# A change to a kernel

A Trainium2 kernel in Tile for eight cores. Each change is traced through the code before it is run; then its result is given, and at the end why.

## The inputs

From the reference program:

~~~python
kernel_name = 'mk_decoder_postln_d1_seqx_r4_14c534'
~~~

The reference program's inputs, by name, type and shape, before any split over the cores:

~~~text
x: bfloat16 [4, 512, 256]
ctx_1024: bfloat16 [4, 512, 256]
L0_attn_Wq: bfloat16 [256, 128]
L0_attn_Wk: bfloat16 [256, 128]
L0_attn_Wg1: bfloat16 [256, 16]
L0_attn_Wg2: bfloat16 [16, 128]
L0_attn_Wv: bfloat16 [256, 256]
L0_attn_Wg: bfloat16 [256, 256]
L0_attn_bg: bfloat16 [256]
L0_attn_Wo: bfloat16 [256, 256]
L0_xattn_W_q: bfloat16 [256, 256]
L0_xattn_W_k: bfloat16 [256, 256]
L0_xattn_W_v: bfloat16 [256, 256]
L0_xattn_W_o: bfloat16 [256, 256]
L0_xattn_b_o: bfloat16 [256]
L0_ffn_W_r: bfloat16 [256, 256]
L0_ffn_W_k: bfloat16 [256, 256]
L0_ffn_W_v: bfloat16 [256, 256]
L0_ffn_mu_r: bfloat16 [256]
L0_ffn_mu_k: bfloat16 [256]
~~~

## The kernel

This version passes the check below. Parts that the changes do not touch are left out, as marked.

~~~python
import numpy as np
import concourse.bass as bass
import concourse.tile as tile
from concourse import mybir
from concourse.libnrt import PhysicalAddress, get_dma_mask_from_physical, logical_to_physical_core_id
BF = mybir.dt.bfloat16
F32 = mybir.dt.float32
ACTF = mybir.ActivationFunctionType
ALU = mybir.AluOpType
AX = mybir.AxisListType
GROUPS = [list(range(8))]
def input_shard_spec():
    b = (("core_a", "core_b"), None, None)
    return {"x": b, "ctx_1024": b}
def _consts():
    p = np.arange(128)
    ident = np.eye(128)
    ones = np.ones((128, 128))
    ones128 = np.full((128, 128), 1.0 / 128.0)
    later = (p[:, None] > p[None, :]).astype(np.float64)
    ind = (p[:, None] // 8 == np.arange(16)[None, :]).astype(np.float64)
    bd = (p[:, None] // 8 == np.arange(256)[None, :] // 16).astype(np.float64)
    return np.concatenate([ident, ones, ones128, later, ind, bd], axis=1)
def _np_bf16(a):
    import ml_dtypes
    return np.ascontiguousarray(a).astype(ml_dtypes.bfloat16)
def kernel(tc: tile.TileContext, ins: dict, outs: list) -> None:
    nc = tc.nc
    out = outs[0]
    cst_d = nc.inline_tensor(_np_bf16(_consts()), name="cst_tab")
    qm = (np.arange(128)[:, None] // 16 == np.arange(8)[None, :]).astype(np.float64)
    qmask_d = nc.inline_tensor(_np_bf16(np.repeat(qm[:, :, None], 128, axis=2)), name="qmask_tab")
    core = np.zeros((8, 128, 1))
    core[1::2] = 1.0
    core_d = nc.inline_tensor(core.astype(np.float32), name="core_tab")
    from contextlib import ExitStack
    V, A, G = nc.vector, nc.scalar, nc.gpsimd
    mm = nc.tensor.matmul
    with ExitStack() as es:
        sb = es.enter_context(tc.sbuf_pool(name="sb", bufs=1))
        ps2 = es.enter_context(tc.psum_pool(name="ps2", bufs=2))
        ps = es.enter_context(tc.psum_pool(name="ps", bufs=3))
        psa = es.enter_context(tc.psum_pool(name="psa", bufs=1))
        def S(shape, dt, name):
            return sb.tile(shape, dt, name=name)
        def P2(shape, name, dt=F32):
            return ps2.tile(shape, dt, name=name, tag="big")
        def P1(shape, name, dt=F32):
            return ps.tile(shape, dt, name=name, tag="one")
        def PA(shape, name, dt=F32):
            return psa.tile(shape, dt, name=name, tag="av")
        es.enter_context(tc.manual_schedule())
        todo = []
        def at(t, fn, *a):
            todo.append((t, len(todo), fn, a))
        epsc = S([128, 1], F32, "epsc")
        eps8 = S([128, 1], F32, "eps8")
        c40 = S([128, 1], F32, "c40")
        zero = S([128, 128], BF, "zero")
# ... lines 60 to 66 stand in the diff
        V.memset(eps8[:], 8e-5)
        V.memset(c40[:], 40.0)
        V.memset(zero[:], 0.0)
        V.memset(recv[:], 0.0)
        x_d, c_d = ins["x"], ins["ctx_1024"]
        cst = S([128, 784], BF, "cst")
        xo = S([128, 2, 256], BF, "xo")
        xp = S([128, 2, 256], BF, "xp")
        ctx = S([128, 4, 256], BF, "ctx")
        flag = S([128, 1], F32, "flag")
        def wload(eng, name, cols, key):
            t = S([128, 2, cols], BF, name)
            eng.dma_start(out=t[:], in_=ins[key][:, :].rearrange("(n p) c -> p n c", p=128))
            return t
        def bload(eng, name, key):
            t = S([128, 256], BF, name)
            eng.dma_start(out=t[:], in_=ins[key][None, :].to_broadcast((128, 256)))
            return t
        wv = wload(nc.scalar, "wv", 256, "L0_attn_Wv")
        nc.scalar.dma_start(out=cst[:, 0:128], in_=cst_d[:, 0:128])
        nc.scalar.dma_start(out=wg1[:, :, 0:16], in_=ins["L0_attn_Wg1"][:, :].rearrange("(n p) c -> p n c", p=128))
        nc.scalar.dma_start(out=wg2[0:16, :], in_=ins["L0_attn_Wg2"][:, :])
        nc.scalar.preload_act_table_set("natural_log_exp_and_others")
        pid = nc.sync.partition_id()
        half = pid % 2
        nc.sync.dma_start(out=xo[:], in_=x_d[0, bass.ds(half * 256, 256), :].rearrange("(n p) c -> p n c", p=128))
        nc.sync.dma_start(out=xp[:], in_=x_d[0, 0:256, :].rearrange("(n p) c -> p n c", p=128))
        wk = wload(nc.sync, "wk", 128, "L0_attn_Wk")
        wq = wload(nc.sync, "wq", 128, "L0_attn_Wq")
        nc.sync.dma_start(out=flag[:], in_=core_d[bass.ds(pid, 1), :, :].rearrange("a p c -> p (a c)"))
        wg = wload(nc.sync, "wg", 256, "L0_attn_Wg")
        bg = bload(nc.sync, "bg", "L0_attn_bg")
        nc.sync.dma_start(out=ctx[:], in_=c_d[0].rearrange("(n p) c -> p n c", p=128))
        xwk = wload(nc.sync, "xwk", 256, "L0_xattn_W_k")
        xwv = wload(nc.sync, "xwv", 256, "L0_xattn_W_v")
        wo = wload(nc.sync, "wo", 256, "L0_attn_Wo")
        xwq = wload(nc.sync, "xwq", 256, "L0_xattn_W_q")
        bo = bload(nc.sync, "bo", "L0_xattn_b_o")
        xwo = wload(nc.sync, "xwo", 256, "L0_xattn_W_o")
        fwr = wload(nc.sync, "fwr", 256, "L0_ffn_W_r")
# ... lines 107 to 109 left out
        qmask = S([128, 8, 128], BF, "qmask")
        nc.gpsimd.dma_start(out=cst[:, 128:784], in_=cst_d[:, 128:784])
        with nc.allow_non_contiguous_dma(reason="256 two-byte values each"):
            nc.gpsimd.dma_start(out=mu[:, 0, :], in_=ins["L0_ffn_mu_r"].rearrange("(n p) -> p n", p=128))
            nc.gpsimd.dma_start(out=mu[:, 1, :], in_=ins["L0_ffn_mu_k"].rearrange("(n p) -> p n", p=128))
        nc.gpsimd.dma_start(out=qmask[:], in_=qmask_d[:, :, :])
        ident = cst[:, 0:128]
        ones = cst[:, 128:256]
# ... lines 118 to 120 left out
        bdm = cst[:, 528:784]
        va = S([128, 4, 16, 17], BF, "va")
        G.memset(va[:, :, :, 16:17], 1.0)
        def transpose(dst, src):
            nc.tensor.transpose(dst, src, ident)
        psum = {}
        def tsl(T):
            return slice(T * 128, (T + 1) * 128)
        def transposes(src, j, name):
            pt = psum[name] = P1([128, 2, 256], name, BF)
            for i in range(2):
                for c in range(2):
                    transpose(pt[:, c, i * 128 : (i + 1) * 128], src[:, j + i, c * 128 : (c + 1) * 128])
        wvc = S([128, 2, 256], BF, "wvc")
        wvm = S([128, 32], F32, "wvm")
        wvr = S([128, 2, 16, 16, 8], BF, "wvr")
        def head_means():
            V.tensor_reduce(wvm[:], wv[:].rearrange("p c (h v) -> p (c h) v", v=16), AX.X, ALU.add)
            V.tensor_scalar(wvm[:], wvm[:], 1.0 / 16.0, None, ALU.mult)
        def centre(c):
            V.tensor_tensor(
                wvc[:, c, :].rearrange("p (h v) -> p h v", v=16),
                wv[:, c, :].rearrange("p (h v) -> p h v", v=16),
                wvm[:, 16 * c : 16 * c + 16].unsqueeze(2).to_broadcast((128, 16, 16)),
                ALU.subtract,
            )
        def replicate(eng, c, b):
            eng.tensor_copy(
                out=wvr[:, c, 8 * b : 8 * b + 8],
                in_=wvc[:, c, :].rearrange("p (h v) -> p v h", v=16)[:, 8 * b : 8 * b + 8, :].unsqueeze(3).to_broadcast((128, 8, 16, 8)),
            )
        wg1T = S([128, 256], BF, "wg1T")
        wgg = S([128, 2, 128], BF, "wgg")
        def g1t():
            p = psum["g1"] = P1([128, 256], "g1p", BF)
            for c in range(2):
                transpose(p[:, c * 128 : (c + 1) * 128], wg1[:, c, :])
        def g12():
            p = psum["g12"] = P1([128, 2, 128], "ggp")
            for c in range(2):
                mm(p[:, c, :], lhsT=wg1T[:, c * 128 : (c + 1) * 128], rhs=wg2[:], start=True, stop=True)
        xoT = S([128, 2, 256], BF, "xoT")
        xpT = S([128, 2, 256], BF, "xpT")
        qkT = S([128, 2, 256], BF, "qkT")
        ga = S([128, 2, 128], F32, "ga")
# ... lines 166 to 182 stand in the diff
            G.memset(gz[:, :, 0:1], 0.0)
            G.tensor_copy(out=gz[:, :, 1:128], in_=g[:, 1, 1:128].unsqueeze(1).to_broadcast((128, 8, 127)))
        vrs = S([128, 2, 2, 8, 128], BF, "vrs")
        u = S([128, 2, 2, 8, 128], BF, "u")
        st = S([128, 2, 2, 8, 128], BF, "st")
        w = S([128, 2, 2, 8, 128], BF, "w")
        def values(name, T, b, j0=0, n=8):
            vr = psum[name] = P2([128, n, 128], name)
            for j in range(n):
                for c in range(2):
                    mm(vr[:, j, :], lhsT=wvr[:, c, 8 * b + j0 + j].rearrange("p h k -> p (h k)"), rhs=xoT[:, c, tsl(T)], start=c == 0, stop=c == 1)
        def vcopy(name, T, b):
            A.copy(out=vrs[:, T, b], in_=psum[name][:])
        def umul(eng, T, b, j0=0, n=8, name=None):
            src = psum[name][:] if name else vrs[:, T, b, j0 : j0 + n]
            eng.tensor_tensor(u[:, T, b, j0 : j0 + n], src, qkT[:, 0, tsl(T)].unsqueeze(1).to_broadcast((128, n, 128)), ALU.mult)
        def wmul(eng, T, b, j0=0, n=8):
            eng.tensor_tensor(w[:, T, b, j0 : j0 + n], st[:, T, b, j0 : j0 + n], qkT[:, 1, tsl(T)].unsqueeze(1).to_broadcast((128, n, 128)), ALU.mult)
        def scan(T, b, j, n=1):
            V.tensor_tensor_scan(
                st[:, T, b, j : j + n, :].rearrange("p j f -> p (j f)"),
                g[:, T, :] if n == 1 else gz[:, 0:n, :].rearrange("p j f -> p (j f)"),
                u[:, T, b, j : j + n, :].rearrange("p j f -> p (j f)"),
                0.0,
                ALU.mult,
                ALU.add,
            )
        def scans(T, b, j0, j1):
            for j in range(j0, j1):
                scan(T, b, j)
        at(2.6, head_means)
        at(3.5, centre, 0)
        at(3.5, g1t)
        at(3.9, lambda: V.tensor_copy(out=wg1T[:], in_=psum["g1"][:]))
        at(4.0, replicate, G, 0, 0)
        at(4.1, centre, 1)
        at(4.3, g12)
        at(4.45, replicate, V, 1, 0)
        at(4.5, transposes, xo, 0, "xoTp")
        at(5.0, lambda: V.tensor_copy(out=wgg[:], in_=psum["g12"][:]))
        at(5.0, replicate, G, 0, 1)
# ... lines 224 to 255 stand in the diff
        vt = S([128, 3, 256], BF, "vt")
        er = S([128, 3, 128], F32, "er")
        kt = S([128, 3, 128], BF, "kt")
        dec = S([128, 2, 128], F32, "dec")
        qd = S([128, 3, 128], BF, "qd")
        bds = S([128, 2, 256], BF, "bds")
        def tokens(name, w_, pool):
            p = psum[name] = pool([128, 3, 128], name)
            for i, (a, n) in enumerate(tm):
                for c in range(2):
                    mm(p[:, i, :], lhsT=(xoT, xpT)[a][:, c, tsl(n)], rhs=w_[:, c, :], start=c == 0, stop=c == 1)
        def tvalues(i):
            a, n = tm[i]
            p = psum["vp%d" % i] = P1([128, 256], "vp")
            for c in range(2):
                mm(p[:], lhsT=(xoT, xpT)[a][:, c, tsl(n)], rhs=wvc[:, c, :], start=c == 0, stop=c == 1)
        def tvcopy(i):
            p = psum["vp%d" % i]
            if tm[i][0]:
                A.activation(vt[:, i, :], p[:], ACTF.Copy, scale=flag[:])
            else:
                A.copy(out=vt[:, i, :], in_=p[:])
        def tgates_a():
            A.activation(gt[:], psum["kt"][:], ACTF.Abs)
            A.activation(gt[:], gt[:], ACTF.Exp, scale=-1.0)
            A.activation(gt[:], gt[:], ACTF.Ln, bias=1.0)
        def tgates_b():
            V.scalar_tensor_tensor(ltok[:], psum["kt"][:], 0.0, gt[:], ALU.min, ALU.subtract)
        def suffix():
            rp = psum["rp"] = P1([128, 3, 128], "rp")
            mm(rp[:, 0, :], lhsT=later, rhs=ltok[:, 0, :], start=True, stop=False)
            mm(rp[:, 0, :], lhsT=ones, rhs=ltok[:, 1, :], start=False, stop=True)
            mm(rp[:, 1, :], lhsT=later, rhs=ltok[:, 1, :], start=True, stop=True)
            mm(rp[:, 2, :], lhsT=later, rhs=ltok[:, 2, :], start=True, stop=True)
        def states():
            stp = psum["st"] = P1([128, 2, 256], "stp")
            mm(stp[:, 0, :], lhsT=kt[:, 0, :], rhs=vt[:, 0, :], start=True, stop=False)
            mm(stp[:, 0, :], lhsT=kt[:, 1, :], rhs=vt[:, 1, :], start=False, stop=True)
            mm(stp[:, 1, :], lhsT=kt[:, 2, :], rhs=vt[:, 2, :], start=True, stop=True)
        def decay(T):
            V.tensor_tensor_scan(dec[:, T, :], g[:, T, :], zero[:], 1.0, ALU.mult, ALU.add)
# ... lines 297 to 328 stand in the diff
        def gate_mm(T):
            zp = psum["z"] = P1([128, 256], "zp")
            for c in range(2):
                mm(zp[:], lhsT=xoT[:, c, tsl(T)], rhs=wg[:, c, :], start=c == 0, stop=False)
            mm(zp[:], lhsT=ones128, rhs=bg[:], start=False, stop=True)
        def gate_a(T):
            A.activation(zc[:, T, :], psum["z"][:], ACTF.Relu, bias=c40[:])
            A.activation(ez[:, T, :], zc[:, T, :], ACTF.Exp, scale=-1.0, bias=c40[:])
        def gate_b(T):
            A.activation(ez[:, T, :], ez[:, T, :], ACTF.Ln, bias=1.0)
# ... lines 339 to 352 stand in the diff
        qbds = S([128, 2, 2, 8, 128], BF, "qbds")
        mvs, rss = {}, {}
        def ln_stats(yp, name):
            st6 = S([128, 6], F32, name + "6")
            mvs[name] = S([128, 2], F32, name + "mv")
            V.bn_stats(out=st6[:], in_=yp)
            V.bn_aggr(out=mvs[name][:], in_=st6[:])
        def ln_rs(name):
            rs = rss[name] = S([128, 1], F32, name + "rs")
            A.activation(rs[:], mvs[name][:, 1:2], ACTF.Ln, bias=epsc[:])
            A.activation(rs[:], rs[:], ACTF.Exp, scale=-0.5)
        def ln_out(yp, name, dst):
            V.tensor_scalar(dst, yp, mvs[name][:, 0:1], rss[name][:], ALU.subtract, ALU.mult)
        def transpose_tile(src, name):
            pt = psum[name] = P1([128, 2, 128], name, BF)
            for c in range(2):
                transpose(pt[:, c, :], src[:, c * 128 : (c + 1) * 128])
        sqs = S([128, 2, 256], F32, "sqs")
        ss = S([128, 2, 16], F32, "ss")
        ogs = S([128, 2, 256], F32, "ogs")
        ogn = S([128, 2, 256], BF, "ogn")
        ogT = S([128, 2, 2, 128], BF, "ogT")
        x1T = S([128, 2, 2, 128], BF, "x1T")
        qs = S([128, 2, 2, 128], BF, "qs")
        def o_mm(T):
            op = psum["o%d" % T] = P1([128, 256], "op")
            opv = op[:].rearrange("p (h v) -> p h v", v=16)
            mm(op[:], lhsT=qd[:, T, :], rhs=bds[:, T, :], start=True, stop=False, skip_group_check=True)
            if T == 1:
                mm(op[:], lhsT=qd[:, 2, :], rhs=bds[:, 0, :], start=False, stop=False, skip_group_check=True)
            for b in range(2):
                for j in range(8):
                    mm(opv[:, :, 8 * b + j], lhsT=w[:, T, b, j, :], rhs=ind, start=False, stop=True, skip_group_check=True)
        def o_sq(T):
            op = psum["o%d" % T]
            A.activation(sqs[:, T, :], op[:], ACTF.Square)
        def o_sum(T):
            V.tensor_reduce(ss[:, T, :], sqs[:, T, :].rearrange("p (h v) -> p h v", v=16), AX.X, ALU.add)
            V.tensor_tensor(ogs[:, T, :], psum["o%d" % T][:], gate[:, T, :], ALU.mult)
        def o_rs(T):
            A.activation(ss[:, T, :], ss[:, T, :], ACTF.Ln, scale=1.0 / 16.0, bias=eps8[:])
            A.activation(ss[:, T, :], ss[:, T, :], ACTF.Exp, scale=-0.5)
        def o_norm(T):
            V.tensor_tensor(
                ogn[:, T, :].rearrange("p (h v) -> p h v", v=16),
                ogs[:, T, :].rearrange("p (h v) -> p h v", v=16),
                ss[:, T, :].unsqueeze(2).to_broadcast((128, 16, 16)),
                ALU.mult,
            )
        def y1_mm(T):
            yp = psum["y1%d" % T] = P1([128, 256], "y1")
            mm(yp[:], lhsT=ident, rhs=xo[:, T, :], start=True, stop=False)
            for c in range(2):
                mm(yp[:], lhsT=ogT[:, T, c, :], rhs=wo[:, c, :], start=False, stop=c == 1)
        def q_mm(T):
            qp = psum["q%d" % T] = P1([128, 2, 128], "qp")
            for d in range(2):
                for c in range(2):
                    mm(qp[:, d, :], lhsT=xwq[:, c, d * 128 : (d + 1) * 128], rhs=x1T[:, T, c, :], start=c == 0, stop=c == 1)
        def q_bd(T, d):
            V.tensor_tensor(qbds[:, T, d], qmask[:], qs[:, T, d, :].unsqueeze(1).to_broadcast((128, 8, 128)), ALU.mult)
        def evac(copy, dst, name):
            copy(out=dst, in_=psum[name][:])
        def tail(T, copy, times):
            n = "t%d" % T
            steps = [
                (o_mm, T),
                (o_sq, T),
                (o_sum, T),
                (o_rs, T),
                (o_norm, T),
                (transpose_tile, ogn[:, T, :], n + "og"),
                (evac, copy, ogT[:, T], n + "og"),
                (y1_mm, T),
                (lambda: ln_stats(psum["y1%d" % T][:], n + "l1"),),
                (ln_rs, n + "l1"),
                (lambda: ln_out(psum["y1%d" % T][:], n + "l1", x1s[:, T, :]),),
                (transpose_tile, x1s[:, T, :], n + "x1"),
                (evac, copy, x1T[:, T], n + "x1"),
                (q_mm, T),
                (evac, copy, qs[:, T], "q%d" % T),
                (q_bd, T, 0),
                (q_bd, T, 1),
            ]
# ... lines 437 to 451 stand in the diff
            p = psum["kc"] = P1([128, 512], "kcp")
            for c in range(2):
                mm(p[:], lhsT=xwk[:, c, d * 128 : (d + 1) * 128], rhs=ctxT[:, c, :], start=c == 0, stop=c == 1)
        def vc_mm(k):
            p = psum["vc%d" % k] = P1([128, 256], "vcp")
            for c in range(2):
                mm(p[:], lhsT=ctxT[:, c, k * 128 : (k + 1) * 128], rhs=xwv[:, c, :], start=c == 0, stop=c == 1)
# ... lines 459 to 473 stand in the diff
        wvT = S([128, 2, 256], BF, "wvT")
        fT = S([128, 2, 2, 256], BF, "fT")
        def mu_prep():
            G.tensor_copy(out=muf[:], in_=mu[:])
            G.tensor_scalar(omu[:], muf[:], -1.0, 1.0, ALU.mult, ALU.add)
        def f_tr(i, wf):
            pt = psum["f%d" % i] = P1([128, 2, 256], "fwt", BF)
            for d in range(2):
                for c in range(2):
                    transpose(pt[:, c, d * 128 : (d + 1) * 128], wf[:, d, c * 128 : (c + 1) * 128])
        def f_scale(i):
# ... lines 485 to 493 stand in the diff
                at(t + 0.7, f_scale, i)
        units = [(T, d, k) for T in (1, 0) for d in range(2) for k in range(4)]
        pts = {}
        def scores(n):
            T, d, k = units[n]
            scp = psum["s%d" % n] = P2([128, 8, 128], "scp")
            for hh in range(2):
                mm(scp[:, 4 * hh : 4 * hh + 4, :], lhsT=kcT[:, d, k * 128 : (k + 1) * 128], rhs=qbds[:, T, d, 4 * hh : 4 * hh + 4, :], start=True, stop=True)
        def expo(n):
            pts[n] = sb.tile([128, 8, 128], BF, name="pt", tag="pt", bufs=4)
            A.activation(pts[n][:], psum["s%d" % n][:], ACTF.Exp, scale=0.25)
        def av(n):
            T, d, k = units[n]
            if d + k == 0:
# ... lines 508 to 520 stand in the diff
        def a_norm(T):
            avp = psum["av%d" % T]
            V.reciprocal(rc[:, T, :], avp[:, :, 16])
            V.tensor_tensor(at_[:, T, :].rearrange("p (h v) -> p h v", v=16), avp[:, :, 0:16], rc[:, T, :].unsqueeze(2).to_broadcast((128, 16, 16)), ALU.mult)
        def y2_a(T):
            y2 = psum["y2%d" % T] = P1([128, 256], "y2")
            mm(y2[:], lhsT=ident, rhs=x1s[:, T, :], start=True, stop=False)
            mm(y2[:], lhsT=ones128, rhs=bo[:], start=False, stop=False)
        def y2_b(T):
            for c in range(2):
                mm(psum["y2%d" % T][:], lhsT=atT[:, T, c, :], rhs=xwo[:, c, :], start=False, stop=c == 1)
        def finish(T, times):
            n = "t%d" % T
            steps = [
                (a_norm, T),
                (transpose_tile, at_[:, T, :], n + "at"),
                (evac, V.tensor_copy, atT[:, T], n + "at"),
                (y2_a, T),
                (y2_b, T),
                (lambda: ln_stats(psum["y2%d" % T][:], n + "l2"),),
                (ln_rs, n + "l2"),
                (lambda: ln_out(psum["y2%d" % T][:], n + "l2", x2[:, T, :]),),
                (transpose_tile, x2[:, T, :], n + "x2"),
                (evac, V.tensor_copy, x2T[:, :, 1 + T * 128 : 129 + T * 128], n + "x2"),
            ]
# ... lines 546 to 585 stand in the diff
            V.tensor_tensor(y3[:, T, :], psum["fo%d" % T][:], er_[:, T, :], ALU.mult)
# ... lines 587 to 624 stand in the diff
        def send(arm, to, dst, src, sem):
            me = phys(arm, arm.logical % 8)
            pa = PhysicalAddress.from_phys(phys(arm, to), node_id=arm.node_id_4)
            cc.remote_dma(dst, src, remote_sem=sem, pid=pa.pnc, routing_id=pa.rid, dma_engine_mask=get_dma_mask_from_physical(me, phys(arm, to)))
        def incs(arm, senders, to):
            return sum(get_dma_mask_from_physical(phys(arm, r), phys(arm, to)).bit_count() for r in senders)
        ov = out[:, :, :].rearrange("b (h t p) c -> t p (b h) c", h=2, p=128)
        def exchange_last():
            G.tensor_copy(out=lastc[:], in_=x2T[:, :, 256])
            for arm in tc.SwitchCoreId([mybir.EngineType.Pool]):
                r = arm.logical % 8
                if r % 2 == 0:
                    send(arm, r + 1, recv[:], lastc[:], cc.sems[0])
                else:
                    cc.wait_inc(cc.sems[0], incs(arm, [r - 1], r), acquire=[recv[:]])
        def gather(T):
# ... lines 641 to 654 stand in the diff
~~~

## The check

Each version is built for the chip and then run in the instruction-level simulator with its race detector on. The run must end, and the outputs must be finite and agree with the reference within bounds. A version can fail by a data race, a semaphore race, a deadlock, NaN or inf, wrong values, a read of memory that it has not written, or a refusal by the build. The simulator fills memory that was never written with NaN and refuses most reads of bytes that still belong to an earlier tile. Tile gives a tile its slot at its first write; tiles of one tag take their slots in the order in which the code first writes them, while other ready work may be reordered; a deadlock over slots is found when the kernel is built.

## Change 1, to the kernel above

~~~diff
--- before.py
+++ after.py
@@ -60,7 +60,7 @@
         wg1 = S([128, 2, 128], BF, "wg1")
         wg2 = S([128, 128], BF, "wg2")
         recv = S([128, 2], BF, "recv")
-        every = S([128, 2, 8, 256], BF, "every")
+        every = [S([128, 8, 256], BF, f"every{T}") for T in range(2)]
         V.memset(wg1[:], 0.0)
         V.memset(wg2[:], 0.0)
         V.memset(epsc[:], 1e-5)
@@ -166,17 +166,19 @@
         lown = S([128, 2, 128], F32, "lown")
         g = S([128, 2, 128], F32, "g")
         gz = S([128, 8, 128], F32, "gz")
-        def lanes(name, w_):
-            p = psum[name] = P1([128, 256], name)
-            for c in range(2):
-                mm(p[:], lhsT=w_[:, c, :], rhs=xoT[:, c, :], start=c == 0, stop=c == 1)
+        def lanes(name, w_, T):
+            p = psum[name, T] = P1([128, 128], name)
+            for c in range(2):
+                mm(p[:], lhsT=w_[:, c, :], rhs=xoT[:, c, tsl(T)], start=c == 0, stop=c == 1)
+        def lcopy(name, i, T):
+            A.copy(out=qkT[:, i, tsl(T)], in_=psum[name, T][:])
         def gates_a(T):
-            A.activation(ga[:, T, :], psum["kg"][:, tsl(T)], ACTF.Abs)
+            A.activation(ga[:, T, :], psum["kg", T][:], ACTF.Abs)
             A.activation(ga[:, T, :], ga[:, T, :], ACTF.Exp, scale=-1.0)
         def gates_b(T):
             A.activation(ga[:, T, :], ga[:, T, :], ACTF.Ln, bias=1.0)
         def gates_c(T):
-            V.scalar_tensor_tensor(lown[:, T, :], psum["kg"][:, tsl(T)], 0.0, ga[:, T, :], ALU.min, ALU.subtract)
+            V.scalar_tensor_tensor(lown[:, T, :], psum["kg", T][:], 0.0, ga[:, T, :], ALU.min, ALU.subtract)
         def gates_d(T):
             A.activation(g[:, T, :], lown[:, T, :], ACTF.Exp, scale=1.0 / 16.0)
         def gates_rep():
@@ -224,32 +226,32 @@
         at(5.1, transposes, xp, 0, "xpTp")
         at(5.15, lambda: A.copy(out=xoT[:, :, 128:256], in_=psum["xoTp"][:, :, 128:256]))
         at(5.4, lambda: V.tensor_copy(out=xoT[:, :, 0:128], in_=psum["xoTp"][:, :, 0:128]))
-        at(5.5, lambda: A.copy(out=xpT[:], in_=psum["xpTp"][:]))
-        at(5.6, replicate, V, 1, 1)
-        at(5.7, lanes, "kg", wgg)
-        at(6.1, lanes, "k", wk)
-        at(6.3, gates_a, 1)
-        at(6.6, values, "vr10a", 1, 0, 0, 4)
-        at(6.9, lambda: A.copy(out=qkT[:, 0, :], in_=psum["k"][:]))
-        at(7.1, gates_b, 1)
-        at(7.4, gates_c, 1)
-        at(7.6, umul, V, 1, 0, 0, 4, "vr10a")
-        at(7.7, gates_d, 1)
-        at(8.1, values, "vr10b", 1, 0, 4, 4)
-        at(8.2, gates_rep)
-        at(8.3, scans, 1, 0, 0, 4)
-        at(9.7, umul, V, 1, 0, 4, 4, "vr10b")
-        at(10.6, scans, 1, 0, 4, 8)
-        at(9.0, values, "vr11", 1, 1)
-        at(10.4, vcopy, "vr11", 1, 1)
-        at(11.0, lanes, "q", wq)
-        at(11.6, lambda: A.copy(out=qkT[:, 1, :], in_=psum["q"][:]))
-        at(11.4, umul, G, 1, 1, 4, 4)
-        at(12.0, umul, V, 1, 1, 0, 4)
-        at(12.6, wmul, G, 1, 0)
-        at(13.0, scan, 1, 1, 0, 4)
-        at(14.5, scan, 1, 1, 4, 4)
-        at(16.2, wmul, V, 1, 1)
+        at(5.45, lambda: V.tensor_copy(out=xpT[:], in_=psum["xpTp"][:]))
+        at(5.6, lanes, "kg", wgg, 1)
+        at(5.7, lanes, "k", wk, 1)
+        at(5.8, replicate, V, 1, 1)
+        at(5.85, values, "vr10a", 1, 0, 0, 4)
+        at(5.9, gates_a, 1)
+        at(6.4, lcopy, "k", 0, 1)
+        at(6.5, gates_b, 1)
+        at(6.9, gates_c, 1)
+        at(7.0, umul, V, 1, 0, 0, 4, "vr10a")
+        at(7.1, gates_d, 1)
+        at(7.3, values, "vr10b", 1, 0, 4, 4)
+        at(7.5, gates_rep)
+        at(7.8, scans, 1, 0, 0, 4)
+        at(8.9, umul, V, 1, 0, 4, 4, "vr10b")
+        at(9.7, scans, 1, 0, 4, 8)
+        at(8.2, values, "vr11", 1, 1)
+        at(9.1, vcopy, "vr11", 1, 1)
+        at(10.0, lanes, "q", wq, 1)
+        at(10.6, lcopy, "q", 1, 1)
+        at(10.4, umul, G, 1, 1, 4, 4)
+        at(11.1, umul, V, 1, 1, 0, 4)
+        at(11.6, wmul, G, 1, 0)
+        at(12.0, scan, 1, 1, 0, 4)
+        at(14.0, scan, 1, 1, 4, 4)
+        at(15.5, wmul, V, 1, 1)
         tm = [(1, 0), (1, 1), (0, 0)]
         gt = S([128, 3, 128], F32, "gt")
         ltok = S([128, 3, 128], BF, "ltok")
@@ -297,32 +299,37 @@
         def qdecay():
             G.tensor_tensor(qd[:, 0:2, :], dec[:], qkT[:, 1, :].rearrange("p (t f) -> p t f", t=2), ALU.mult)
             G.tensor_scalar(qd[:, 2, :], qd[:, 1, :], dec[:, 0, 127:128], None, ALU.mult)
-        at(7.5, tokens, "kt", wgg, P1)
-        at(8.2, tgates_a)
-        at(9.65, tgates_b)
-        at(10.3, suffix)
-        at(10.8, tokens, "kp", wk, PA)
-        at(11.1, lambda: A.activation(er[:], psum["rp"][:], ACTF.Exp, scale=1.0 / 16.0))
+        at(6.9, tokens, "kt", wgg, P1)
+        at(7.6, tgates_a)
+        at(8.85, tgates_b)
+        at(9.2, suffix)
+        at(9.6, tokens, "kp", wk, PA)
+        at(10.2, lambda: A.activation(er[:], psum["rp"][:], ACTF.Exp, scale=1.0 / 16.0))
         for i in range(3):
-            at(11.3 + i * 0.3, tvalues, i)
-            at(11.9 + i * 0.4, tvcopy, i)
-        at(12.5, lambda: V.tensor_tensor(kt[:], psum["kp"][:], er[:], ALU.mult))
-        at(13.3, states)
-        at(14.3, lambda: V.tensor_tensor(bds[:], psum["st"][:], bdm.unsqueeze(1).to_broadcast((128, 2, 256)), ALU.mult))
-        at(12.9, gates_a, 0)
-        at(13.3, gates_b, 0)
-        at(13.7, gates_c, 0)
-        at(13.8, gates_d, 0)
-        at(14.2, decay, 1)
-        at(14.4, decay, 0)
-        at(14.7, qdecay)
-        at(13.0, values, "vr00", 0, 0)
-        at(14.1, vcopy, "vr00", 0, 0)
-        at(14.0, values, "vr01", 0, 1)
-        at(15.0, vcopy, "vr01", 0, 1)
-        at(15.8, umul, G, 0, 0, 0, 4)
-        at(16.9, umul, G, 0, 0, 4, 4)
-        at(18.0, umul, G, 0, 1)
+            at(10.3 + i * 0.3, tvalues, i)
+            at(10.8 + i * 0.4, tvcopy, i)
+        at(11.3, lambda: V.tensor_tensor(kt[:], psum["kp"][:], er[:], ALU.mult))
+        at(12.2, states)
+        at(13.2, lambda: V.tensor_tensor(bds[:], psum["st"][:], bdm.unsqueeze(1).to_broadcast((128, 2, 256)), ALU.mult))
+        at(11.3, lanes, "kg", wgg, 0)
+        at(11.4, lanes, "k", wk, 0)
+        at(11.5, lanes, "q", wq, 0)
+        at(11.9, gates_a, 0)
+        at(12.3, gates_b, 0)
+        at(12.35, lcopy, "k", 0, 0)
+        at(12.36, lcopy, "q", 1, 0)
+        at(12.7, gates_c, 0)
+        at(12.8, gates_d, 0)
+        at(13.2, decay, 1)
+        at(13.4, decay, 0)
+        at(13.7, qdecay)
+        at(12.3, values, "vr00", 0, 0)
+        at(14.3, vcopy, "vr00", 0, 0)
+        at(13.5, values, "vr01", 0, 1)
+        at(15.2, vcopy, "vr01", 0, 1)
+        at(15.2, umul, G, 0, 0, 0, 4)
+        at(16.3, umul, G, 0, 0, 4, 4)
+        at(17.4, umul, G, 0, 1)
         ez = S([128, 2, 256], F32, "ez")
         zc = S([128, 2, 256], F32, "zc")
         gate = S([128, 2, 256], F32, "gate")
@@ -339,14 +346,14 @@
             A.activation(ez[:, T, :], ez[:, T, :], ACTF.Exp, scale=-1.0)
         def gate_out(T):
             V.scalar_tensor_tensor(gate[:, T, :], zc[:, T, :], 40.0, ez[:, T, :], ALU.subtract, ALU.mult)
-        at(15.0, gate_mm, 1)
-        at(15.9, gate_a, 1)
-        at(16.8, gate_b, 1)
-        at(17.6, gate_out, 1)
-        at(19.7, gate_mm, 0)
-        at(20.2, gate_a, 0)
-        at(21.0, gate_b, 0)
-        at(24.3, gate_out, 0)
+        at(12.2, gate_mm, 1)
+        at(12.9, gate_a, 1)
+        at(13.7, gate_b, 1)
+        at(15.45, gate_out, 1)
+        at(18.9, gate_mm, 0)
+        at(21.0, gate_a, 0)
+        at(23.0, gate_b, 0)
+        at(24.5, gate_out, 0)
         x2 = S([128, 2, 256], BF, "x2")
         x2T = S([128, 2, 260], BF, "x2T")
         x1s = S([128, 2, 256], BF, "x1s")
@@ -437,15 +444,15 @@
             assert len(steps) == len(times)
             for t, (fn, *a) in zip(times, steps):
                 at(t, fn, *a)
-        tail(1, A.copy, [17.0, 17.6, 18.0, 18.5, 18.95, 19.5, 19.8, 20.2, 20.8, 21.5, 22.0, 22.6, 23.0, 23.4, 24.0, 24.4, 25.0])
-        at(16.95, scans, 0, 0, 0, 3)
-        at(19.3, scans, 0, 0, 3, 7)
-        at(21.25, scan, 0, 0, 7)
-        at(21.3, scan, 0, 1, 0)
-        at(21.35, wmul, G, 0, 0)
-        at(22.5, scans, 0, 1, 1, 7)
-        at(25.6, scan, 0, 1, 7)
-        at(25.9, wmul, V, 0, 1)
+        tail(1, A.copy, [16.1, 16.7, 17.1, 17.6, 18.0, 18.5, 18.8, 19.1, 19.8, 20.4, 20.9, 21.5, 21.9, 22.2, 22.8, 23.1, 23.7])
+        at(16.0, scans, 0, 0, 0, 3)
+        at(18.3, scans, 0, 0, 3, 7)
+        at(20.2, scan, 0, 0, 7)
+        at(20.25, scan, 0, 1, 0)
+        at(20.25, wmul, G, 0, 0)
+        at(21.3, scans, 0, 1, 1, 6)
+        at(24.3, scans, 0, 1, 6, 8)
+        at(24.4, wmul, V, 0, 1)
         ctxT = S([128, 2, 512], BF, "ctxT")
         kcT = S([128, 2, 512], BF, "kcT")
         def kc_mm(d):
@@ -459,15 +466,14 @@
         def vc_copy(k):
             A.copy(out=va[:, k, :, 0:16], in_=psum["vc%d" % k][:].rearrange("p (h v) -> p h v", v=16))
         for i, j in enumerate((0, 2)):
-            at(17.55 + i * 0.4, transposes, ctx, j, "ctxTp%d" % i)
-            at(17.9 + i * 0.9, lambda j=j, i=i: A.copy(out=ctxT[:, :, j * 128 : (j + 2) * 128], in_=psum["ctxTp%d" % i][:]))
+            at(14.6 + i * 0.1, transposes, ctx, j, "ctxTp%d" % i)
+            at(15.9 + i * 0.1, lambda j=j, i=i: A.copy(out=ctxT[:, :, j * 128 : (j + 2) * 128], in_=psum["ctxTp%d" % i][:]))
         for d in range(2):
-            at(20.7 + d * 1.1, kc_mm, d)
-            at(21.8 + d * 0.3, lambda d=d: A.copy(out=kcT[:, d, :], in_=psum["kc"][:]))
+            at((16.5, 17.5)[d], kc_mm, d)
+            at((17.2, 18.2)[d], lambda d=d: A.copy(out=kcT[:, d, :], in_=psum["kc"][:]))
         for k in range(4):
-            t = (22.7, 23.2, 24.3, 24.9)[k]
-            at(t, vc_mm, k)
-            at(t + 0.5, vc_copy, k)
+            at((17.9, 18.55, 19.4, 20.3)[k], vc_mm, k)
+            at((18.3, 19.2, 19.9, 20.5)[k], vc_copy, k)
         muf = S([128, 2, 2], F32, "muf")
         omu = S([128, 2, 2], F32, "omu")
         wmix = S([128, 2, 2, 2, 256], BF, "wmix")
@@ -485,9 +491,9 @@
             for c in range(2):
                 G.tensor_scalar(wmix[:, i, 0, c, :], fT[:, i, c, :], muf[:, i, c : c + 1], None, ALU.mult)
                 G.tensor_scalar(wmix[:, i, 1, c, :], fT[:, i, c, :], omu[:, i, c : c + 1], None, ALU.mult)
-        at(25.0, mu_prep)
+        at(24.0, mu_prep)
         for i, wf in ((0, fwr), (1, fwk), (2, fwv)):
-            t = (29.0, 31.0, 32.9)[i]
+            t = (28.0, 29.5, 31.0)[i]
             at(t, f_tr, i, wf)
             at(t + 0.3, evac, V.tensor_copy, fT[:, i] if i < 2 else wvT[:], "f%d" % i)
             if i < 2:
@@ -508,13 +514,98 @@
                 psum["av%d" % T] = PA([128, 16, 17], "av")
             for h in range(8):
                 mm(psum["av%d" % T][:, 8 * d + h, :], lhsT=pts[n][:, h, :], rhs=va[:, k, 8 * d + h, :], start=d + k + h == 0, stop=k == 3, skip_group_check=True)
-        E1, E0 = 26.1, 36.5
+        E1, E0 = 25.0, 34.5
         for n in range(16):
             t = E1 + 0.95 * n if n < 8 else E0 + 0.95 * (n - 8)
             at(t, expo, n)
             at(t - 0.9, scores, n)
             at(t + 0.95, av, n)
-        tail(0, V.tensor_copy, [26.6, 27.3, 27.6, 28.9, 29.2, 29.7, 30.0, 30.1, 30.8, 31.8, 32.2, 32.7, 33.0, 33.2, 33.8, 34.2, 34.9])
+        tail(0, V.tensor_copy, [25.7, 26.3, 26.6, 27.2, 27.6, 28.1, 28.4, 28.7, 29.3, 29.8, 30.3, 30.9, 31.2, 31.4, 32.0, 32.4, 33.0])
+        mbd = S([128, 2, 8, 16], BF, "mbd")
+        pq = S([128, 2, 512], BF, "pq")
+        nmax = S([128, 1], BF, "nmax")
+        safe_f = S([1, 1], F32, "safe_f")
+        safe = S([1, 1], mybir.dt.int32, "safe")
+        reg = {}
+        def m_mm():
+            p = psum["m"] = P1([128, 2, 8, 16], "mq")
+            for d in range(2):
+                for c in range(2):
+                    blk = xwq[:, c, d * 128 : (d + 1) * 128]
+                    mm(p[:, d].rearrange("p h v -> p (h v)"), lhsT=blk, rhs=blk, start=c == 0, stop=c == 1)
+        def m_mask():
+            V.tensor_tensor(mbd[:], psum["m"][:], qmask[:, :, 0:16].unsqueeze(1).to_broadcast((128, 2, 8, 16)), ALU.mult)
+        def kn_mm(d):
+            p = psum["kn"] = P1([128, 512], "kn")
+            mm(p[:], lhsT=mbd[:, d].rearrange("p h v -> p (h v)"), rhs=kcT[:, d, :], start=True, stop=True)
+        def kn_mul(d):
+            V.tensor_tensor(pq[:, d, :], psum["kn"][:], kcT[:, d, :], ALU.mult)
+        def kn_sum():
+            p = psum["n2"] = P1([128, 4, 2, 8], "n2")
+            for k in range(4):
+                for d in range(2):
+                    mm(p[:, k, d, :], lhsT=pq[:, d, k * 128 : (k + 1) * 128], rhs=qmask[:, :, 0], start=True, stop=True)
+        def kn_max():
+            V.tensor_reduce(nmax[:], psum["n2"][:].rearrange("p k d h -> p (k d h)"), AX.X, ALU.max)
+        def kn_t():
+            p = psum["nt"] = P1([1, 128], "nt")
+            mm(p[:], lhsT=nmax[:], rhs=ident, start=True, stop=True)
+        def kn_cmp():
+            V.tensor_reduce(safe_f[:], psum["nt"][:], AX.X, ALU.max)
+            V.tensor_scalar(safe[:], safe_f[:], 324.0, None, ALU.is_le)
+        ENG = (mybir.EngineType.PE, mybir.EngineType.Activation, mybir.EngineType.DVE)
+        def kn_load():
+            reg["safe"] = nc.values_load(safe[0:1, 0:1], engines=ENG, min_val=0, max_val=1, skip_runtime_bounds_check_because="a comparison's result")
+        at(26.4, m_mm)
+        at(27.25, m_mask)
+        at(27.4, kn_mm, 0)
+        at(28.2, kn_mul, 0)
+        at(28.9, kn_mm, 1)
+        at(29.8, kn_mul, 1)
+        at(30.5, kn_sum)
+        at(30.7, kn_max)
+        at(31.3, kn_t)
+        at(31.6, kn_cmp)
+        at(32.5, kn_load)
+        negm = S([128, 128], BF, "negm")
+        negmT = S([128, 128], BF, "negmT")
+        mrow = S([128, 16], F32, "mrow")
+        mbk = S([128, 2, 8, 128], BF, "mbk")
+        def exact(T):
+            pool = P1 if T else P2
+            for d in range(2):
+                for h in range(8):
+                    p = pool([128, 512], "qk")
+                    mm(p[:], lhsT=qbds[:, T, d, h, :], rhs=kcT[:, d, :], start=True, stop=True)
+                    V.tensor_reduce(mrow[:, 8 * d + h : 8 * d + h + 1], p[:], AX.X, ALU.max)
+            V.memset(negm[:], 0.0)
+            V.tensor_scalar(negm[:, 0:16], mrow[:], -1.0, None, ALU.mult)
+            p = pool([128, 128], "nm", BF)
+            transpose(p[:], negm[:])
+            V.tensor_copy(out=negmT[:], in_=p[:])
+            for d in range(2):
+                V.tensor_tensor(
+                    mbk[:, d],
+                    negmT[:].unsqueeze(1).to_broadcast((128, 8, 128)),
+                    ident[:, 8 * d : 8 * d + 8].unsqueeze(2).to_broadcast((128, 8, 128)),
+                    ALU.mult,
+                )
+            for d in range(2):
+                for k in range(4):
+                    for hh in range(2):
+                        p = pool([128, 4, 128], "sx")
+                        mm(p[:], lhsT=kcT[:, d, k * 128 : (k + 1) * 128], rhs=qbds[:, T, d, 4 * hh : 4 * hh + 4, :], start=True, stop=False)
+                        mm(p[:], lhsT=ones, rhs=mbk[:, d, 4 * hh : 4 * hh + 4, :], start=False, stop=True)
+                        pt = sb.tile([128, 4, 128], BF, name="px", tag="px", bufs=2)
+                        A.activation(pt[:], p[:], ACTF.Exp, scale=0.25)
+                        for h in range(4):
+                            hd = 8 * d + 4 * hh + h
+                            mm(psum["av%d" % T][:, hd, :], lhsT=pt[:, h, :], rhs=va[:, k, hd, :], start=d + k + hh + h == 0, stop=k == 3, skip_group_check=True)
+        def guard(T):
+            with tc.If(reg["safe"] == 0, preferred_fallthrough_block=False):
+                exact(T)
+        at(E0 - 0.3, guard, 1)
+        at(E0 + 0.95 * 8 + 0.25, guard, 0)
         at_ = S([128, 2, 256], BF, "at")
         atT = S([128, 2, 2, 128], BF, "atT")
         rc = S([128, 2, 16], F32, "rc")
@@ -546,40 +637,44 @@
             assert len(steps) == len(times)
             for t, (fn, *a) in zip(times, steps):
                 at(t, fn, *a)
-        finish(1, [35.0, 36.8, 37.1, 37.2, 37.6, 38.2, 38.9, 39.4, 40.0, 40.3])
+        finish(1, [34.3, 35.0, 35.3, 35.4, 36.0, 36.5, 37.2, 37.7, 38.2, 38.5])
         E = E0 + 0.95 * 8
         finish(0, [E + 0.5, E + 1.2, E + 1.5, E - 0.4, E + 1.7, E + 2.3, E + 3.0, E + 3.4, E + 4.0, E + 4.3])
-        x3 = S([128, 2, 256], BF, "x3")
+        x3 = [S([128, 256], BF, f"x3{T}") for T in range(2)]
         er_ = S([128, 2, 256], F32, "er_")
         kr = S([128, 2, 2, 128], BF, "kr")
         ka = S([128, 2, 2, 128], BF, "ka")
         y3 = S([128, 2, 256], F32, "y3")
         def cols(T, i, lo=0, hi=128):
             return slice(1 - i + T * 128 + lo, 1 - i + T * 128 + hi)
-        def f_tiles(T, pool):
-            psum["fr%d" % T] = pool([128, 512], "frk")
+        def f_tiles(T):
+            if T:
+                p = P1([128, 512], "frk")
+                psum["r1"], psum["k1"] = p[:, 0:256], p[:, 256:512].rearrange("p (d f) -> p d f", d=2)
+            else:
+                psum["r0"], psum["k0"] = P2([128, 256], "fr")[:], P2([128, 2, 128], "fk")[:]
         def r_mm(T, i, start):
-            p = psum["fr%d" % T]
-            for c in range(2):
-                mm(p[:, 0:256], lhsT=x2T[:, c, cols(T, i)], rhs=wmix[:, 0, i, c, :], start=start and c == 0, stop=i == 1, skip_group_check=True)
+            p = psum["r%d" % T]
+            for c in range(2):
+                mm(p, lhsT=x2T[:, c, cols(T, i)], rhs=wmix[:, 0, i, c, :], start=start and c == 0, stop=i == 1, skip_group_check=True)
         def k_mm(T, i, lo, hi, start=False):
-            p = psum["fr%d" % T][:, 256:512].rearrange("p (d f) -> p d f", d=2)
+            p = psum["k%d" % T]
             for d in range(2):
                 for c in range(2):
                     mm(p[:, d, lo:hi], lhsT=wmix[:, 1, i, c, d * 128 : (d + 1) * 128], rhs=x2T[:, c, cols(T, i, lo, hi)], start=start and d + c == 0, stop=i == 1, skip_group_check=True)
         def f_relu(T):
-            A.activation(kr[:, T].rearrange("p d f -> p (d f)"), psum["fr%d" % T][:, 256:512], ACTF.Relu)
+            A.activation(kr[:, T], psum["k%d" % T], ACTF.Relu)
         def f_square(T):
             V.tensor_tensor(ka[:, T], kr[:, T], kr[:, T], ALU.mult)
         def sig_a(T):
-            A.activation(er_[:, T, :], psum["fr%d" % T][:, 0:256], ACTF.Exp, scale=-1.0)
+            A.activation(er_[:, T, :], psum["r%d" % T], ACTF.Exp, scale=-1.0)
         def sig_b(T):
             V.tensor_scalar(er_[:, T, :], er_[:, T, :], 1e18, 1.0, ALU.min, ALU.add)
         def sig_c(T):
             A.activation(er_[:, T, :], er_[:, T, :], ACTF.Ln)
             A.activation(er_[:, T, :], er_[:, T, :], ACTF.Exp, scale=-1.0)
         def o3_mm(T):
-            fp = psum["fo%d" % T] = P1([128, 256], "fo")
+            fp = psum["fo%d" % T] = (PA if T else P1)([128, 256], "fo")
             for d in range(2):
                 mm(fp[:], lhsT=ka[:, T, d, :], rhs=wvT[:, d, :], start=d == 0, stop=d == 1)
         def y3_a(T):
@@ -587,38 +682,38 @@
             V.tensor_tensor(y3[:, T, :], y3[:, T, :], x2[:, T, :], ALU.add)
             ln_stats(y3[:, T, :], "t%dl3" % T)
         def y3_b(T):
-            ln_out(y3[:, T, :], "t%dl3" % T, x3[:, T, :])
-        at(42.0, f_tiles, 1, P1)
-        at(42.0, r_mm, 1, 0, True)
-        at(42.5, k_mm, 1, 0, 0, 128)
-        at(43.0, k_mm, 1, 1, 1, 128)
+            ln_out(y3[:, T, :], "t%dl3" % T, x3[T][:])
+        at(39.0, f_tiles, 1)
+        at(39.0, r_mm, 1, 0, True)
+        at(39.5, k_mm, 1, 0, 0, 128)
+        at(40.0, k_mm, 1, 1, 1, 128)
         F = E + 4.6
         at(F - 0.5, lambda: V.tensor_copy(out=x2T[:, :, 0], in_=recv[:]))
-        at(F, f_tiles, 0, P2)
-        at(F, r_mm, 0, 0, True)
-        at(F + 0.2, r_mm, 0, 1, False)
-        at(F + 0.4, k_mm, 0, 0, 0, 128)
+        at(F, r_mm, 1, 1, False)
+        at(F + 0.1, k_mm, 1, 1, 0, 1)
+        at(F + 0.2, f_tiles, 0)
+        at(F + 0.3, r_mm, 0, 0, True)
+        at(F + 0.4, r_mm, 0, 1, False)
+        at(F + 0.5, k_mm, 0, 0, 0, 128, True)
         at(F + 0.6, k_mm, 0, 1, 0, 128)
-        at(F + 0.8, k_mm, 1, 1, 0, 1)
-        at(F + 0.9, r_mm, 1, 1, False)
-        at(F + 0.95, sig_a, 0)
-        at(F + 1.3, sig_b, 0)
-        at(F + 1.8, f_relu, 0)
-        at(F + 1.9, f_relu, 1)
-        at(F + 2.0, sig_c, 0)
-        at(F + 2.0, f_square, 0)
-        at(F + 2.2, f_square, 1)
-        at(F + 2.3, o3_mm, 0)
-        at(F + 2.5, o3_mm, 1)
-        at(F + 2.6, sig_a, 1)
-        at(F + 2.7, sig_b, 1)
-        at(F + 2.8, sig_c, 1)
-        at(F + 3.1, y3_a, 0)
-        at(F + 4.0, y3_a, 1)
+        at(F + 0.4, f_relu, 1)
+        at(F + 0.5, f_square, 1)
+        at(F + 0.7, sig_a, 1)
+        at(F + 0.8, sig_b, 1)
+        at(F + 0.9, sig_a, 0)
+        at(F + 0.95, sig_b, 0)
+        at(F + 1.0, sig_c, 1)
+        at(F + 1.3, o3_mm, 1)
+        at(F + 2.0, f_relu, 0)
+        at(F + 2.2, f_square, 0)
+        at(F + 2.3, sig_c, 0)
+        at(F + 2.4, y3_a, 1)
+        at(F + 2.5, o3_mm, 0)
+        at(F + 3.0, ln_rs, "t1l3")
+        at(F + 3.1, y3_b, 1)
+        at(F + 3.2, y3_a, 0)
         at(F + 4.2, ln_rs, "t0l3")
         at(F + 4.5, y3_b, 0)
-        at(F + 5.2, ln_rs, "t1l3")
-        at(F + 5.5, y3_b, 1)
         lastc = S([128, 2], BF, "lastc")
         def phys(arm, r):
             return logical_to_physical_core_id(arm.logical - arm.logical % 8 + r, arm.node_id_4)
@@ -641,14 +736,14 @@
             for arm in tc.SwitchCoreId([mybir.EngineType.Pool, mybir.EngineType.SP]):
                 r = arm.logical % 8
                 if r:
-                    send(arm, 0, every[:, T, r, :], x3[:, T, :], cc.sems[1 + T])
+                    send(arm, 0, every[T][:, r, :], x3[T][:], cc.sems[1 + T])
                 else:
-                    nc.sync.dma_start(out=ov[T, :, 0, :], in_=x3[:, T, :])
-                    cc.wait_inc(cc.sems[1 + T], incs(arm, range(1, 8), 0), acquire=[every[:, T]])
-                    nc.sync.dma_start(out=ov[T, :, 1:8, :], in_=every[:, T, 1:8, :])
-        at(41.0, exchange_last)
-        at(F + 6.0, gather, 0)
-        at(F + 6.1, gather, 1)
-        cc = es.enter_context(tc.collective(replica_groups=GROUPS, shared_outs=[recv[:], every[:]], sems=3))
+                    nc.sync.dma_start(out=ov[T, :, 0, :], in_=x3[T][:])
+                    cc.wait_inc(cc.sems[1 + T], incs(arm, range(1, 8), 0), acquire=[every[T][:]])
+                    nc.sync.dma_start(out=ov[T, :, 1:8, :], in_=every[T][:, 1:8, :])
+        at(38.7, exchange_last)
+        at(F + 4.6, gather, 1)
+        at(F + 6.1, gather, 0)
+        cc = es.enter_context(tc.collective(replica_groups=GROUPS, shared_outs=[recv[:], every[0][:], every[1][:]], sems=3))
         for t, i, fn, a in sorted(todo, key=lambda e: e[:2]):
             fn(*a)
~~~

### Trace

1. The diff, in order.
 - `every` becomes two tiles `every0`/`every1`.
 - `lanes` works per T in its own [128,128] P1 tile, keyed `psum[name, T]`. `lcopy` fills `qkT[:, i, tsl(T)]`, and `gates_a`/`gates_c` read the new key.
 - All times move. `xpT` is now evacuated by V. `gate_mm(1)` and the ctx transposes come earlier.
 - New bound chain: `m_mm`, `m_mask`, `kn_*` (P1), then `values_load` on PE, Activation and DVE.
 - `guard(T)` wraps `exact(T)` in `tc.If`. `exact` uses P1 for T=1, P2 for T=0, and the tag `px`.
 - `x3` becomes two tiles. `f_tiles` gives T=0 two P2 tiles. `fo1` moves to PA.
 - The finish runs T=1 first, and gather(1) comes before gather(0).

2. PSUM budget. P2 [128,8,128] F32 is 4 KiB, so 2 slots take 4 banks. P1 takes 3 banks and PA takes 1, for 8 in all. New tiles: `qk` [128,512] F32 is 2 KiB, `frk` 2 KiB, `n2` 256 B, `fo` 1 KiB. None outgrows its slot.

3. Do the P1 slots cycle? First writes and last reads:
 - g1 3.5–3.9, g12 4.3–5.0, xoTp 4.5–5.4, xpTp 5.1–5.45, kg1 5.6–6.9, k1 5.7–6.4, kt 6.9–8.85, rp 9.2–10.2, q1 10.0–10.6.
 - vp0 10.3–10.8, vp1 10.6–11.2, vp2 10.9–11.6, kg0 11.3–12.7, k0 11.4–12.35, q0 11.5–12.36.
 - q0's write at 11.5 finds kg0, k0 and vp2 live. It must wait for `tvcopy` 2 at 11.6 on ACT. Does that reader need PE work behind q0? It needs vp2's matmul (10.9) and `tvcopy` 1. Neither is behind q0, so PE only stalls.

4. Next, `states` and `gate_mm(1)` at 12.2 find kg0, k0 and q0 live. Releases come from `lcopy` at 12.35 and 12.36 on ACT and `gates_c` at 12.7 on V. ACT before them holds `gates_a` 11.9 and `gates_b` 12.3. V holds the `kt` multiply 11.3 and `scan` 12.0, fed by `umul` 11.1 on V and earlier. None reads st, z1 or vr00 (12.3), and `gate_a(1)` comes at 12.9. The waits run one way only.

5. The rest of P1.
 - ctxTp0/1 14.6/14.7–15.9/16.0, o1 16.1–17.1, kc0 16.5–17.2, kc1 17.5–18.2, vc0 17.9–18.3, og1 18.5–18.8, vc1 18.55–19.2, z0 18.9–21.0, y11 19.1–20.9, vc2 19.4–19.9, vc3 20.3–20.5. At most three are live.
 - o0 25.7–26.6, m 26.4–27.25, kn0 27.4–28.2, f0 28.0–28.3, og0 28.1–28.4, y10 28.7–30.3, kn1 28.9–29.8, f1 29.5–29.8, n2 30.5–30.7, x1 30.9–31.2, f2 31.0–31.3, nt 31.3–31.6, q0 31.4–32.0. Again at most three.
 - With E = 42.1 and F = 46.7: frk 39.0–47.4, y20 41.7–45.5, at0 43.3–43.6, x20 46.1–46.4, fo0 49.2. This also fits.

6. P2 and PA. vr10a is read at 7.0 before vr11 at 8.2; vr10b at 8.9 before vr00 at 12.3; vr11 at 9.1 before vr01 at 13.5. `scores(n)` lies at least one unit after `expo(n-2)`. The last `expo` is at 41.15, before guard(0) at 42.35 and fr/fk at 46.9. PA: av1 is read at 34.3 and av0 first written at 35.45; av0 is read at 42.6 and fo1 written at 48.0. Every release precedes its wait.

7. Producers for T-split names. `umul` at 7.0 reads `qkT[:,0,128:256]`, written at 6.4. `wmul` at 11.6 reads half 1 of q, written at 10.6. `qdecay` at 13.7 reads both halves; the T=0 copy is at 12.36. `tokens` kt at 6.9 reads `xpT`, evacuated at 5.45. `gates_c(0)` reads `psum["kg", 0]`, written at 11.3. The T=0 chain: `vcopy` 14.3 and 15.2, `umul` 15.2/16.3/17.4, scans 16.0/18.3/20.2/20.25/21.3/24.3, `wmul` 20.25 and 24.4, `o_mm` 25.7. Everything is written first.

8. The bound chain. `m` is blk^T·blk per d. The second `start` in that bank clears bits, not data, per the Trainium skill's PSUM page, and d=0 is already complete. `kn` is mbd^T·k, times k, summed per head by `qmask[:, :, 0]` into [tokens, 8]. A maximum of 324 bounds the norm at 18; the normalised x1 has norm about 16, so scaled scores stay under 72 and exp under about 2e31, finite in F32 and BF. `nmax` in BF is a maximum, not an accumulation. `safe` is int32, written on V at 31.6 and loaded at 32.5 on the three engines that `exact` uses.

9. `exact`, first and last trips. First: d=0, h=0 writes `mrow` column 0; column 15 comes last. `negm` is cleared before columns 0..15 are set, so the transpose reads only written bytes. `mbk[p,h,q]` is negmT times an identity column, so the `ones` matmul adds −max of head 8d+h. The first AV product has `start` true at d+k+hh+h == 0 and clears av's bank bits; the other columns then overwrite at k=0 and accumulate to k=3. Should the branch be skipped, av keeps the unguarded sums. av(7) at 32.6 precedes guard(1) at 34.2, and av(15) at 42.1 precedes guard(0) at 42.35. `a_norm` follows at 34.3 and 42.6.

10. Does the branch break a matmul group left open? y20 and frk are open across guard(0), but `exact(0)` allocates from P2 and writes av0, so their banks are untouched. Semaphores across the If are Tile's; the builder's handling of the If under `manual_schedule` is not printed.

11. The FFN. For T=1, `r_mm(1,0,True)` clears the frk bank, and `k_mm` then overwrites columns 256..511. `k_mm(1,1,1,128)` reads x2T columns 129..255, written at 38.5. Column 128 waits for the T=0 evacuation at 46.4, before `r_mm(1,1)` at 46.7. For T=0, fk has its own bank and now its own `start` (`True` passed), so no stale bits. Column 0 comes from `recv` at 46.2. `f_relu(1)` at 47.1 follows `k_mm(1,1,0,1)` at 46.8.

12. The finish and gather. `y3_b(1)` at F+3.1 follows `ln_rs` at F+3.0, and gather(1) is at F+4.6. `y3_b(0)` at F+4.5 comes before gather(0) at F+6.1. Each T has its own semaphore `cc.sems[1 + T]`, and all cores use the same T order. Slots 1..7 of `every[T]` are written remotely and only 1:8 is read after `acquire=[every[T][:]]`. Both tiles are in `shared_outs`.

13. Weighing. No certain fault appears. The riskiest spots are the early q0/states slots, closed by `lcopy` and `tvcopy` needing only earlier PE work, and the AV writes under `tc.If`, closed by `a_norm` following each guard. The remaining doubt is the builder's treatment of the If. A pass is expected.

Verdict before the run: it passes the check (chance of passing: 75 in 100).

### Result

The version passed the check.

## Why change 1 passed

A near version deadlocked:

~~~text
concourse.bass_interp.DeadlockException: Deadlock detected!
Tile t0at_1842 (needed by I-1843, InstMatmult from kernel.py::125) is waiting for a slot of tag 'one' of pool 'ps' (bufs=3); all of that tag's slots are held by fk_1582, fr_1581, y2_1629.
If the tiles on a line above must be live at the same time, raise bufs= for their tag or give some of them another tag.
Core 0, ins I-1844, InstMatmult from kernel.py::125 deadlocked waiting for instruction I-1843, InstMatmult from kernel.py::125 to start in instruction I-1844
Core 0, ins I-1845, InstTensorCopy from kernel.py::422 deadlocked waiting for instruction I-1844, InstMatmult from kernel.py::125 to complete in instruction I-1845
[cut]
~~~

From that version to this one (the hunks that bear on the fault; one other is left out):

~~~diff
--- before.py
+++ after.py
@@ -648,11 +648,14 @@
         def cols(T, i, lo=0, hi=128):
             return slice(1 - i + T * 128 + lo, 1 - i + T * 128 + hi)
-        def f_tiles(T, pool):
-            psum["r%d" % T] = pool([128, 256], "fr")
-            psum["k%d" % T] = pool([128, 2, 128], "fk")
+        def f_tiles(T):
+            if T:
+                p = P1([128, 512], "frk")
+                psum["r1"], psum["k1"] = p[:, 0:256], p[:, 256:512].rearrange("p (d f) -> p d f", d=2)
+            else:
+                psum["r0"], psum["k0"] = P2([128, 256], "fr")[:], P2([128, 2, 128], "fk")[:]
         def r_mm(T, i, start):
             p = psum["r%d" % T]
             for c in range(2):
-                mm(p[:], lhsT=x2T[:, c, cols(T, i)], rhs=wmix[:, 0, i, c, :], start=start and c == 0, stop=i == 1, skip_group_check=True)
+                mm(p, lhsT=x2T[:, c, cols(T, i)], rhs=wmix[:, 0, i, c, :], start=start and c == 0, stop=i == 1, skip_group_check=True)
         def k_mm(T, i, lo, hi, start=False):
             p = psum["k%d" % T]
@@ -681,13 +684,13 @@
         def y3_b(T):
             ln_out(y3[:, T, :], "t%dl3" % T, x3[T][:])
-        at(39.0, f_tiles, 1, P1)
+        at(39.0, f_tiles, 1)
         at(39.0, r_mm, 1, 0, True)
-        at(39.5, k_mm, 1, 0, 0, 128, True)
+        at(39.5, k_mm, 1, 0, 0, 128)
         at(40.0, k_mm, 1, 1, 1, 128)
         F = E + 4.6
         at(F - 0.5, lambda: V.tensor_copy(out=x2T[:, :, 0], in_=recv[:]))
-        at(F, k_mm, 1, 1, 0, 1)
-        at(F + 0.1, r_mm, 1, 1, False)
-        at(F + 0.2, f_tiles, 0, P2)
+        at(F, r_mm, 1, 1, False)
+        at(F + 0.1, k_mm, 1, 1, 0, 1)
+        at(F + 0.2, f_tiles, 0)
         at(F + 0.3, r_mm, 0, 0, True)
         at(F + 0.4, r_mm, 0, 1, False)
~~~

The easiest place to break was the `ps` pool, whose tag `one` has three slots. For T=1 the FFN sums are opened early, `at(39.0, r_mm, 1, 0, True)`, and must stay open until x2T column 128 arrives from T=0.

The near version gave them two P1 tiles, `fr` and `fk`. With `y2` for T=0, opened by `y2_a` at E - 0.4, all three slots were taken, and `t0at` found none; the message names exactly these three holders. None can go first. `y2_b` needs `atT`, which comes from `t0at`; `r_mm(1,1)` and `k_mm(1,1,0,1)` need `x2T` column 128, which comes after it. The message reports the deadlock and its holders; that a deadlock over slots is found when the kernel is built is stated under "The check".

Here `p = P1([128, 512], "frk")` puts both in one 2 KiB bank: frk, `y2` and `t0at` make three, and `t0x2` follows after `t0at` and `y2` are released.

Sharing the bank needs a second line. `at(39.5, k_mm, 1, 0, 0, 128)` no longer passes `True`, since the Trainium skill's PSUM page says a second start clears the bits of the whole bank, and the open `r1` sum would then be overwritten. `r_mm` comes first, so the k columns find clear bits and overwrite. That mistake was not run.

On a chip. No chip run of this version is shown, and a pass in the simulator leaves that open.

The trace in hindsight. The forecast was right. Step 5 decided it: frk 39.0–47.4, y20 41.7–45.5, at0 43.3–43.6 and x20 46.1–46.4 never exceed three slots; step 11 gave the bank's single start. No step that bears on the result is false. Step 1's "All times move" is false: the calls from `at(2.6, head_means)` to the `xoT` copy at 5.4 keep their times. Step 2 counts `frk` and `fo` among the new tiles, although the older code already had both.

Step 13 ranked other places as riskiest, although the near version failed at the slots counted in step 5. That step's list leaves out the T=1 tiles of `finish`, some of `tail` and those of `exact(1)`; counted, the `finish` ones fit: `t1at` 35.0–35.3, `y2` 35.4–37.7, `t1x2` 38.2–38.5, all before frk.

Steps 10 and 13 rested on the builder's treatment of `tc.If`, which is not printed; the pass settles that it builds. Whether the run entered `exact` is not shown.

To carry over. When an accumulation is opened early and held across another tile's chain, count the slots of its tag until the chain that feeds its last matmul ends. If two sums that are open at once on the same quadrants are merged into one PSUM bank to save a slot, check that only the first matmul issued there has a start.
